# A change to a kernel

A Trainium2 kernel in Tile for eight cores. Each change is traced through the code before it is run; then its result is given, and at the end why.

## The inputs

From the reference program:

~~~python
kernel_name = 'mk_seq_preln_d1_jaxref_r4_d279df'
_drawn_inputs = setup_float32
def setup_float32(seed: int=0):
    np.random.seed(seed)
    _w = jnp.asarray
    def _L0_attn_setup():
        import jax, jax.numpy as jnp
        import numpy as np
        N_HEADS = 16
        def _rope_tables(C, d_head):
            i = jnp.arange(d_head // 2, dtype=jnp.float32)
            theta = jnp.power(10000.0, -2.0 * (i - 1.0) / d_head)
            ang = jnp.arange(C, dtype=jnp.float32)[:, None] * theta[None, :]
            return (jnp.cos(ang), jnp.sin(ang))
        def _rotate(t, cos, sin):
            te, to = (t[..., 0::2], t[..., 1::2])
            re = te * cos - to * sin
            ro = te * sin + to * cos
            return jnp.stack([re, ro], axis=-1).reshape(t.shape)
        key = jax.random.key(0)
        k1, k2, k3 = jax.random.split(key, 3)
        B, C, D = (2, 512, 256)
        x = jax.random.normal(k1, (B, C, D), dtype=jnp.float32)
        Wqkv = jax.random.normal(k2, (D, 3 * D), dtype=jnp.float32) * 0.02
        Wout = jax.random.normal(k3, (D, D), dtype=jnp.float32) * 0.02
        bout = jnp.zeros((D,), dtype=jnp.float32)
        return {'x': x, 'Wqkv': Wqkv, 'Wout': Wout, 'bout': bout}
    _L0_attn_in = _L0_attn_setup()
    def _L0_ffn_setup():
        import jax, jax.numpy as jnp
        import numpy as np
        D_MODEL = 256
        EXPERT_DIM = 128
        N_EXPERTS = 8
        TOP_K = 2
        def _sq_relu(h):
            return jnp.square(jax.nn.relu(h))
        key = jax.random.key(0)
        ks = jax.random.split(key, 6)
        s = 0.02
        x = jax.random.normal(ks[0], (2, 512, D_MODEL), dtype=jnp.float32)
        Ws1 = jax.random.normal(ks[1], (D_MODEL, EXPERT_DIM), dtype=jnp.float32) * s
        Ws2 = jax.random.normal(ks[2], (EXPERT_DIM, D_MODEL), dtype=jnp.float32) * s
        W1 = jax.random.normal(ks[3], (N_EXPERTS, D_MODEL, EXPERT_DIM), dtype=jnp.float32) * s
        W2 = jax.random.normal(ks[4], (N_EXPERTS, EXPERT_DIM, D_MODEL), dtype=jnp.float32) * s
        Wr = jax.random.normal(ks[5], (D_MODEL, N_EXPERTS), dtype=jnp.float32) * s
        return {'x': x, 'Ws1': Ws1, 'Ws2': Ws2, 'W1': W1, 'W2': W2, 'Wr': Wr}
    _L0_ffn_in = _L0_ffn_setup()
    _d = {'L0_attn_x': _L0_attn_in['x'], 'L0_attn_Wqkv': _L0_attn_in['Wqkv'], 'L0_attn_Wout': _L0_attn_in['Wout'], 'L0_attn_bout': _L0_attn_in['bout'], 'L0_ffn_Ws1': _L0_ffn_in['Ws1'], 'L0_ffn_Ws2': _L0_ffn_in['Ws2'], 'L0_ffn_W1': _L0_ffn_in['W1'], 'L0_ffn_W2': _L0_ffn_in['W2'], 'L0_ffn_Wr': _L0_ffn_in['Wr']}
    _x0 = _d['L0_attn_x']
    _d['L0_attn_x'] = jax.random.normal(jax.random.fold_in(jax.random.key(0), 1), (8, 1024, 256), dtype=_x0.dtype)
    del _x0
    return _d
def setup_float32(seed=0):
    import zlib
    import numpy as np
    out = dict(_drawn_inputs(seed))
    spreads = {'L0_attn_bout': (0.0, 0.1)}
    factors = {}
    for name, (base, spread) in spreads.items():
        noise = np.random.default_rng([zlib.crc32(name.encode()), seed]).standard_normal(out[name].shape)
        drawn = base * np.exp(spread * noise) if base else spread * noise
        out[name] = jnp.asarray(drawn.astype(out[name].dtype))
    for name, factor in factors.items():
        out[name] = (out[name] * factor).astype(out[name].dtype)
    return out
def setup_inputs():
    return {k: jnp.asarray(v).astype(jnp.bfloat16) for k, v in setup_float32(0).items()}
~~~

## The kernel

This version passes the check below.

~~~python
import ml_dtypes
import numpy as np
from concourse import mybir, bass
import concourse.tile as tile
AF = mybir.ActivationFunctionType
ALU = mybir.AluOpType
ET = mybir.EngineType
F32 = mybir.dt.float32
BF = mybir.dt.bfloat16
C, D, H, DH, E, F = 1024, 256, 16, 16, 8, 128
CORES = ("core_a", "core_b", "hbm")
CHUNKS = [(0, 2), (2, 2), (4, 2), (6, 1), (7, 1)]
STREAM = [(0, 0), (1, 0), (0, 1), (0, 2), (0, 3), (1, 1), (1, 2), (1, 3)] + [(c, g) for c in (2, 3, 4) for g in range(4)]
BIG = 1.0e30
EPS = 1e-5
def input_shard_spec():
    return {"L0_attn_x": (CORES, None, None)}
def _tables():
    i = np.arange(DH // 2, dtype=np.float32)
    theta = np.power(np.float32(10000.0), np.float32(-2.0) * (i - np.float32(1.0)) / np.float32(DH)).astype(np.float32)
    ang = (np.arange(C, dtype=np.float32)[:, None] * theta[None, :]).astype(np.float32)
    cos, sin = np.cos(ang.astype(np.float64)), np.sin(ang.astype(np.float64))
    cs = np.zeros((32, C), np.float32)
    for d in range(DH):
        cs[d] = cos[:, d // 2]
        cs[16 + d] = (-1.0 if d % 2 == 0 else 1.0) * sin[:, d // 2]
    cs = np.tile(cs, (4, 1))
    ident = np.eye(128, dtype=np.float32)
    perm = np.zeros((128, 128), np.float32)
    for b in range(4):
        for j in range(16):
            perm[32 * b + j, 32 * b + j] = 1.0
            perm[32 * b + (j ^ 1), 32 * b + 16 + j] = 1.0
    r = np.arange(128)
    dup = ((r[:, None] // 32 == r[None, :] // 32) & (r[:, None] % 16 == r[None, :] % 16)).astype(np.float32)
    sel = np.zeros((128, 8, 128), np.float32)
    for e in range(8):
        sel[e, e, :] = -BIG
    bf = ml_dtypes.bfloat16
    small = np.concatenate([ident, perm, dup], axis=1).astype(bf)
    return small, cs.astype(bf), sel.reshape(128, -1)[:8].astype(bf)
class Pair(list):
    pass
def _rounds(q0, nq):
    segs = [("d", kt, q0, nq) for kt in range(8)]
    segs += [("n", kt, max(q0, kt), q0 + nq - max(q0, kt)) for kt in range(q0 + nq)]
    rounds, cur, used = [], [], 0
    for s in segs:
        if used + s[3] > 4:
            rounds.append((cur, used * 128))
            cur, used = [], 0
        cur.append(s + (used * 128,))
        used += s[3]
    rounds.append((cur, used * 128))
    return rounds
def kernel(tc, ins, outs):
    nc = tc.nc
    out = outs[0]
    small_n, cs_n, sel_n = _tables()
    small_d = nc.inline_tensor(small_n)
    cs_d = nc.inline_tensor(cs_n)
    sel_d = nc.inline_tensor(sel_n)
    x_d = ins["L0_attn_x"]
    with (
        tc.tile_pool(name="const", bufs=1) as cp,
        tc.tile_pool(name="exps", bufs=16) as ep,
        tc.tile_pool(name="work", bufs=2) as wp,
        tc.tile_pool(name="dram", bufs=2, space=bass.MemoryType.DRAM) as dp_pool,
        tc.tile_pool(name="sc", bufs=3, space=bass.MemoryType.PSUM) as scp,
        tc.tile_pool(name="yb", bufs=1, space=bass.MemoryType.PSUM) as ybp,
        tc.tile_pool(name="ms", bufs=1, space=bass.MemoryType.PSUM) as msp,
        tc.manual_schedule(engines={ET.PE, ET.Activation, ET.DVE, ET.Pool}),
    ):
        x_sb = cp.tile([128, 8, D], BF, name="x_sb")
        xv = x_d[0].rearrange("(t p) d -> p t d", p=128)
        wqkv = cp.tile([128, 2, 3 * D], BF, name="wqkv")
        wv = ins["L0_attn_Wqkv"][:, :].rearrange("(k p) n -> p k n", p=128)
        small = cp.tile([128, 384], BF, name="small")
        cs = cp.tile([128, C], BF, name="cs")
        nc.sync.dma_start(out=x_sb[:, 0:2, :], in_=xv[:, 0:2, :])
        nc.scalar.dma_start(out=small[:], in_=small_d[:, :])
        nc.scalar.dma_start(out=wqkv[:], in_=wv)
        for t in range(1, 4):
            nc.sync.dma_start(out=x_sb[:, 2 * t:2 * t + 2, :], in_=xv[:, 2 * t:2 * t + 2, :])
        nc.sync.dma_start(out=cs[:], in_=cs_d[:, :])
        ident, perm, dup = small[:, 0:128], small[:, 128:256], small[:, 256:384]
        eps = cp.tile([128, 8], F32, name="eps")
        nc.vector.memset(eps[:], EPS)
        mhalf = cp.tile([128, 8], F32, name="mhalf")
        nc.vector.memset(mhalf[:], -0.5)
        warm = cp.tile([128, 8], F32, name="warm")
        nc.scalar.activation(warm[:], eps[:], AF.Exp)
        ones = cp.tile([1, 128], BF, name="ones")
        nc.vector.memset(ones[:], 1.0)
        pad1 = cp.tile([128, 64], BF, name="pad1")
        nc.vector.memset(pad1[:], 0.0)
        nc.vector.memset(pad1[:, 16:32], 1.0)
        nc.vector.memset(pad1[:, 48:64], 1.0)
        pad16 = cp.tile([128, 32], BF, name="pad16")
        nc.vector.memset(pad16[:], 1.0)
        warmp = cp.tile([128, 8], F32, name="warmp")
        nc.gpsimd.tensor_tensor(warmp[:, 0:1], eps[:, 0:1], mhalf[:, 0:1], op=ALU.pow)
        def mm4(o, w, rhs, start, stop):
            for r in range(4):
                nc.tensor.matmul(o[32 * r:32 * r + 32], w[:, 32 * r:32 * r + 32], rhs, start=start, stop=stop)
        def rstd_of(mv, n):
            ve = wp.tile([128, 8], F32, name="ve")
            nc.vector.tensor_scalar(ve[:, :n], mv[:, :n, 1], EPS, None, op0=ALU.add)
            rs = wp.tile([128, 8], F32, name="rs", bufs=4)
            nc.gpsimd.tensor_tensor(rs[:, :n], ve[:, :n], mhalf[:, :n], op=ALU.pow)
            return rs
        def stats(src, n):
            st = wp.tile([128, 2, 6], F32, name="st")
            mv = wp.tile([128, 2, 2], F32, name="mv", bufs=4)
            for j in range(n):
                nc.vector.bn_stats(st[:, j, :], src[:, j, :])
            for j in range(n):
                nc.vector.bn_aggr(mv[:, j, :], st[:, j, :])
            return mv, rstd_of(mv, n)
        def norm(src, n, mr=None, second=None):
            mv, rs = mr or stats(src, n)
            xn = wp.tile([128, 2, D], BF, name="xn", bufs=4)
            for j in range(n):
                (second if second is not None and j else nc.vector).tensor_scalar(xn[:, j, :], src[:, j, :], mv[:, j, 0:1], rs[:, j:j + 1], op0=ALU.subtract, op1=ALU.mult)
            return xn
        rawq = cp.tile([128, 4, C], BF, name="rawq")
        rawk = cp.tile([128, 4, C], BF, name="rawk")
        raws = (rawq, rawk)
        qp = cp.tile([128, 4, C], BF, name="qp")
        kp = cp.tile([128, 4, C], BF, name="kp")
        kd = cp.tile([128, 4, C], BF, name="kd")
        v = cp.tile([128, 8, H, 48], BF, name="v")
        xnT = cp.tile([128, 2, C], BF, name="xnT")
        kraw, qraw = rawk, rawq
        def misc():
            return msp.tile([128, 512], F32, name="mst", tag="ms")
        wqk = cp.tile([128, 2, 2, H, 32], BF, name="wqk")
        def prep_wqk():
            for s in range(2):
                for k in range(2):
                    src = wqkv[:, k, s * D + 64:(s + 1) * D].rearrange("p (h i two) -> p h i two", h=12, two=2)
                    dst = wqk[:, s, k, 4:].rearrange("p h (b i two) -> p h b i two", b=2, two=2)
                    nc.gpsimd.tensor_copy(dst[:, :, 0].rearrange("p h i two -> p h (i two)"), src.rearrange("p h i two -> p h (i two)"))
                    nc.gpsimd.tensor_copy(dst[:, :, 1, :, 0], src[:, :, :, 1])
                    nc.gpsimd.tensor_copy(dst[:, :, 1, :, 1], src[:, :, :, 0])
        def proj_mm(g, s, c0, n, ps):
            for k in range(2):
                for r in range(4):
                    h = 4 * g + r
                    w = wqkv[:, k, s * D + h * 16:s * D + h * 16 + 32] if g == 0 else wqk[:, s, k, h, :]
                    nc.tensor.matmul(ps[32 * r:32 * r + 32, :n], w, xnT[:, k, c0:c0 + n], start=k == 0, stop=k == 1)
        def proj(g, s, hf):
            sl = slice(hf * 512, (hf + 1) * 512)
            ps = misc()
            proj_mm(g, s, hf * 512, 512, ps)
            nc.vector.tensor_copy(raws[s][:, g, sl], ps[:])
            if g:
                nc.gpsimd.tensor_tensor((qp, kp)[s][:, g, sl], raws[s][:, g, sl], cs[:, sl], op=ALU.mult)
        def permute(g, s, c0, n):
            sl = slice(c0, c0 + n)
            ps = misc()
            mm4(ps[:, :n], perm, raws[s][:, g, sl], True, True)
            nc.vector.tensor_tensor((qp, kp)[s][:, g, sl], ps[:, :n], cs[:, sl], op=ALU.mult)
        def kdup(g, c0, n):
            sl = slice(c0, c0 + n)
            ps = misc()
            mm4(ps[:, :n], dup, kp[:, g, sl], True, True)
            nc.vector.tensor_copy(kd[:, g, sl], ps[:, :n])
        def vproj(t2):
            ps = misc()
            for j in range(2):
                t = t2 * 2 + j
                for k in range(2):
                    mm4(ps[:, j * 256:(j + 1) * 256], xnT[:, k, t * 128:(t + 1) * 128], wqkv[:, k, 2 * D:], k == 0, k == 1)
            nc.vector.tensor_copy(v[:, t2 * 2:t2 * 2 + 2, :, 16:32], ps[:].rearrange("p (t h d) -> p t h d", t=2, h=H))
        mr, xns = {}, {}
        def qstats(t):
            mr[t] = stats(x_sb[:, 2 * t:2 * t + 2, :], 2)
        def qnorm(t):
            xns[t] = norm(x_sb[:, 2 * t:2 * t + 2, :], 2, mr[t])
        def qT(t):
            xn = xns[t]
            tp = misc()
            tp = tp[:].bitcast(BF).rearrange("p (k t) -> p k t", k=4)
            for j in range(2):
                for k in range(2):
                    nc.tensor.transpose(tp[:, k, j * 128:(j + 1) * 128], xn[:, j, k * 128:(k + 1) * 128], ident)
            if t:
                nc.vector.tensor_copy(xnT[:, :, t * 256:(t + 1) * 256], tp[:, 0:2, :])
            else:
                nc.vector.tensor_copy(xnT[:, 0, 0:256], tp[:, 0, :])
                nc.scalar.copy(xnT[:, 1, 0:256], tp[:, 1, :])
        def qP(t):
            sl = slice(t * 256, (t + 1) * 256)
            if t == 0:
                ps = scp.tile([128, 2, 512], F32, name="sct", tag="sc")
                proj_mm(0, 1, 0, 256, ps[:, 0, :])
                proj_mm(0, 0, 0, 256, ps[:, 1, :])
                nc.vector.tensor_copy(rawk[:, 0, sl], ps[:, 0, 0:256])
                nc.scalar.copy(rawq[:, 0, sl], ps[:, 1, 0:256])
            else:
                ps = ybp.tile([128, 512], F32, name="ybt", tag="yb") if t < 3 else misc()
                proj_mm(0, 1, t * 256, 256, ps[:, 256:512])
                nc.vector.tensor_copy(rawk[:, 0, sl], ps[:, 256:512])
                if t == 1:
                    proj_mm(0, 0, t * 256, 256, ps[:, 0:256])
                    nc.vector.tensor_copy(rawq[:, 0, sl], ps[:, 0:256])
        qstats(0)
        qstats(1)
        qnorm(0)
        qT(0)
        qstats(2)
        qnorm(1)
        qP(0)
        qT(1)
        qstats(3)
        qnorm(2)
        wout = cp.tile([128, 2, 4, D], BF, name="wout")
        bout = cp.tile([1, D], BF, name="bout")
        w1 = cp.tile([128, 9, 2, F], BF, name="w1")
        w2 = cp.tile([128, 9, D], BF, name="w2")
        wr = cp.tile([128, 2, E], BF, name="wr")
        sel = cp.tile([8, 8, F], BF, name="sel")
        def late_loads():
            for r, j in [(r, j) for r in range(4) for j in range(2)]:
                nc.sync.dma_start(out=wout[32 * r + 16 * j:32 * r + 16 * j + 16, j, :, :], in_=ins["L0_attn_Wout"][:, :].rearrange("(g q p) n -> q p g n", g=4, q=4)[r])
            nc.sync.dma_start(out=boutb[:], in_=ins["L0_attn_bout"][:].rearrange("(a n) -> a n", a=1).partition_broadcast(128))
            nc.sync.dma_start(out=bout[:], in_=ins["L0_attn_bout"][:].rearrange("(a n) -> a n", a=1))
            nc.sync.dma_start(out=wr[:], in_=ins["L0_ffn_Wr"][:, :].rearrange("(k p) e -> p k e", p=128))
            nc.sync.dma_start(out=sel[:], in_=sel_d[:, :].rearrange("p (e f) -> p e f", e=8))
            nc.sync.dma_start(out=w1[:, 0], in_=ins["L0_ffn_Ws1"][:, :].rearrange("(k p) f -> p k f", p=128))
            for e in range(8):
                nc.sync.dma_start(out=w1[:, 1 + e], in_=ins["L0_ffn_W1"][e].rearrange("(k p) f -> p k f", p=128))
            nc.sync.dma_start(out=w2[:, 0], in_=ins["L0_ffn_Ws2"][:, :])
            nc.sync.dma_start(out=w2[:, 1:], in_=ins["L0_ffn_W2"][:, :, :].rearrange("e p d -> p e d"))
        xb = cp.tile([128, 7, D], F32, name="xb")
        boutb = cp.tile([128, D], BF, name="boutb")
        def add_bias(t):
            nc.gpsimd.tensor_tensor(xb[:, t, :], x_sb[:, t, :], boutb[:], op=ALU.add)
        def memsets():
            nc.gpsimd.memset(v[:, :, :, 0:16], 0.0)
            nc.gpsimd.memset(v[:, :, :, 32:48], 0.0)
            nc.gpsimd.memset(wout[:], 0.0)
            prep_wqk()
            late_loads()
        P = lambda *a: lambda: proj(*a)
        jobs = [
            [lambda: qP(1), lambda: qT(2), lambda: qnorm(3)],
            [lambda: qP(2), lambda: qT(3), memsets],
            [lambda: qP(3)],
            [lambda: permute(0, 1, 0, 512)],
            [lambda: permute(0, 0, 0, 512)],
            [lambda: kdup(0, 0, 512)],
            [lambda: vproj(0)],
            [lambda: vproj(1)],
            [P(1, 1, 0)],
            [P(1, 0, 0)],
            [P(1, 1, 1)],
            [lambda: kdup(1, 0, 512)],
        ]
        for g in (2, 3):
            jobs += [[P(g, 1, 0)], [P(g, 0, 0)], [P(g, 1, 1)], [lambda g=g: kdup(g, 0, 512)]]
        jobs += [[P(0, 0, 1)], [lambda: permute(0, 0, 512, 512)], [lambda: permute(0, 1, 512, 512)], [lambda: kdup(0, 512, 512)]]
        for g in range(1, 4):
            jobs += [[P(g, 0, 1)], [lambda g=g: kdup(g, 512, 512)]]
        jobs += [[lambda: vproj(2)], [lambda: vproj(3)]]
        for t in range(7):
            jobs[8 + 2 * t].append(lambda t=t: add_bias(t))
        yn = cp.tile([128, 5, 4, 128], BF, name="yn")
        def scores(g, rnd):
            segs, used = rnd
            sc = [scp.tile([128, 2, 512], F32, name="sct", tag="sc") for _ in range(2)]
            for kind, kt, qt, n, c0 in segs:
                for r in range(4):
                    if kind == "d":
                        ks, qs, p = kraw, qraw, slice(32 * r, 32 * r + 16)
                    else:
                        ks, qs, p = kd, qp, slice(32 * r, 32 * r + 32)
                    nc.tensor.matmul(sc[r // 2][:, r % 2, c0:c0 + n * 128], ks[p, g, kt * 128:(kt + 1) * 128], qs[p, g, qt * 128:(qt + n) * 128], start=True, stop=True)
            ets = []
            for i in range(2):
                et = ep.tile([128, 2, 512], BF, name="et", tag="et")
                nc.scalar.activation(et[:, :, :used], sc[i][:, :, :used], AF.Exp, scale=0.25)
                for kind, kt, qt, n, c0 in segs:
                    if kind == "n" and kt == qt:
                        a = et[:, :, c0:c0 + 128]
                        nc.gpsimd.affine_select(out=a, in_=a, pattern=[[0, 2], [1, 128]], compare_op=ALU.is_ge, fill=0.0, base=0, channel_multiplier=-1)
                ets.append(et)
            return ets
        seen = set()
        dq = []
        def accumulate(c, g, rnd, ets, yb, last):
            q0, nq = CHUNKS[c]
            segs, used = rnd
            parts = [(kind, kt, qt + i - q0, c0 + i * 128) for kind, kt, qt, n, c0 in segs for i in range(n)]
            for m, (kind, kt, j, c0) in enumerate(parts):
                for r in range(4):
                    rhs = ets[r // 2][:, r % 2, c0:c0 + 128]
                    a = 16 - 16 * j
                    if kind == "d":
                        lhs = (pad1[:, 32:64] if j else pad1[:, 16:48]) if nq == 2 else pad16[:]
                    else:
                        lhs = v[:, kt, 4 * g + r, a:a + 32]
                    st = (c, g, r) not in seen
                    seen.add((c, g, r))
                    o0 = 128 if kind == "d" else 0
                    nc.tensor.matmul(yb[32 * r:32 * r + 32, o0:o0 + 128], lhs, rhs, start=st, stop=last and m == len(parts) - 1, skip_group_check=True)
        recs = {}
        def early_rec(c, g, yb):
            recs[c, g] = wp.tile([128, 128], F32, name="rec")
            dq.append(lambda: nc.vector.reciprocal(recs[c, g][:], yb[:, 128:256]))
        def finish(c, g, yb):
            if (c, g) in recs:
                while dq:
                    dq.pop(0)()
                nc.vector.tensor_tensor(yn[:, c, g, :], yb[:, 0:128], recs[c, g][:], op=ALU.mult)
                return
            ys = wp.tile([128, 256], F32, name="ys")
            rec = wp.tile([128, 128], F32, name="rec0")
            nc.vector.tensor_copy(ys[:], yb[:, 0:256])
            def norm_part():
                nc.vector.reciprocal(rec[:], ys[:, 128:256])
                nc.vector.tensor_tensor(yn[:, c, g, :], ys[:, 0:128], rec[:], op=ALU.mult)
            dq.append(norm_part)
        def post(c):
            q0, nq = CHUNKS[c]
            tail = c == len(CHUNKS) - 1
            S = {}
            n = nq * 128
            def j_wout():
                S["x1"] = wp.tile([128, 2, D], F32, name="x1")
                ps = misc()
                for j in range(nq):
                    o = ps[:, j * 256:(j + 1) * 256]
                    for g in range(4):
                        mm4(o, yn[:, c, g, :], wout[:, j, g, :], g == 0, g == 3)
                nc.vector.tensor_tensor(S["x1"][:, :nq, :].rearrange("p t d -> p (t d)"), ps[:, :nq * 256], xb[:, q0:q0 + nq, :].rearrange("p t d -> p (t d)"), op=ALU.add)
                S["mr"] = stats(S["x1"], nq)
            def j_xn():
                S["xn"] = norm(S["x1"], nq, S["mr"])
            def j_xT():
                S["xT"] = wp.tile([128, 2, 256], BF, name="xT")
                ps = misc()[:].bitcast(BF).rearrange("p (k t) -> p k t", k=4)
                for j in range(nq):
                    for k in range(2):
                        nc.tensor.transpose(ps[:, k, j * 128:(j + 1) * 128], S["xn"][:, j, k * 128:(k + 1) * 128], ident)
                nc.vector.tensor_copy(S["xT"][:, :, :n], ps[:, 0:2, :n])
            def j_route():
                ps = misc()
                for j in range(nq):
                    for k in range(2):
                        nc.tensor.matmul(ps[:, j * 8:(j + 1) * 8], S["xT"][:, k, j * 128:(j + 1) * 128], wr[:, k, :], start=k == 0, stop=k == 1)
                lg = wp.tile([128, 2, 8], F32, name="lg")
                nc.vector.tensor_copy(lg[:, :nq, :].rearrange("p a b -> p (a b)"), ps[:, :nq * 8])
                mx = wp.tile([128, 2, 8], F32, name="mx")
                dd = wp.tile([128, 2], F32, name="dd")
                ee = wp.tile([128, 2], F32, name="ee")
                np1 = wp.tile([128, 2], F32, name="np1")
                nm = wp.tile([128, 2, 9], BF, name="sm")
                nc.gpsimd.memset(nm[:, :, 0:1], 1.0)
                for j in range(nq):
                    nc.vector.max(mx[:, j, :], lg[:, j, :])
                nc.vector.tensor_tensor(dd[:, :nq], mx[:, :nq, 1], mx[:, :nq, 0], op=ALU.subtract)
                nc.scalar.activation(ee[:, :nq], dd[:, :nq], AF.Exp)
                S["rt"] = lg, mx, ee, np1, nm
            def j_nm():
                lg, mx, ee, np1, nm = S["rt"]
                nc.vector.tensor_scalar(np1[:, :nq], ee[:, :nq], 1.0, 1.0, op0=ALU.add, op1=ALU.is_le)
                for j in range(nq):
                    nc.vector.tensor_scalar(nm[:, j, 1:9], lg[:, j, :], mx[:, j, 0:1], np1[:, j:j + 1], op0=ALU.is_ge, op1=ALU.mult)
                S["nm"] = nm
            def j_mask():
                ps = misc()[:].bitcast(BF)
                for j in range(nq):
                    nc.tensor.transpose(ps[0:9, j * 128:(j + 1) * 128], S["nm"][:, j, :], ident)
                mT = wp.tile([9, 256], BF, name="mT9")
                nc.vector.tensor_copy(mT[:, :n], ps[0:9, :n])
                md = dp_pool.tile([9, n], BF, name="md")
                nc.sync.dma_start(out=md[:, :], in_=mT[:, :n])
                S["mb"] = wp.tile([128, 9, 256], BF, name="mb", bufs=1)
                nc.sync.dma_start(out=S["mb"][:, :, :n], in_=md[:, :].rearrange("e t -> (e t)").rearrange("(a n) -> a n", a=1).partition_broadcast(128).rearrange("p a (e t) -> p (a e) t", e=9))
            def j_up(e0):
                if e0 == 0:
                    S["h"] = wp.tile([128, 9, 256], BF, name="h")
                ps = misc()
                ne = min(2 // nq, 9 - e0)
                for i in range(ne):
                    for k in range(2):
                        mm4(ps[:, i * n:(i + 1) * n], w1[:, e0 + i, k, :], S["xT"][:, k, :n], k == 0, k == 1)
                r = wp.tile([128, 512], BF, name="r")
                rv = r[:, :ne * n].rearrange("p (e t) -> p e t", e=ne)
                nc.vector.scalar_tensor_tensor(rv, ps[:, :ne * n].rearrange("p (e t) -> p e t", e=ne), 0.0, S["mb"][:, e0:e0 + ne, :n], op0=ALU.max, op1=ALU.mult)
                nc.gpsimd.tensor_tensor(S["h"][:, e0:e0 + ne, :n], rv, rv, op=ALU.mult)
            def j_down(j, part):
                if j == 0 and part == 0:
                    S["o"] = cp.tile([128, nq, D], BF, name=f"o{q0}")
                if part == 0:
                    S["dp"] = misc()
                ps = S["dp"]
                for e in ((0, 1, 2, 3, 4), (5, 6, 7, 8))[part]:
                    mm4(ps[:, 0:256], S["h"][:, e, j * 128:(j + 1) * 128], w2[:, e, :], e == 0, e == 8)
                if part == 1:
                    nc.vector.tensor_tensor(S["o"][:, j, :], ps[:, 0:256], S["x1"][:, j, :], op=ALU.add)
            def j_send():
                ev = cp.tile([128, 8, nq, D], BF, name=f"ev{q0}")
                with tc.collective(replica_groups=[list(range(8))], shared_outs=[ev[:]], sems=1) as cc:
                    (recv,) = cc.sems
                    inc = cc.remote_dma_broadcast_einops(ev[:].rearrange("p r t d -> p r (t d)"), S["o"][:].rearrange("p t d -> p (t d)"), remote_sem=recv, repeat="R p f -> S p R f")
                    cc.wait_inc(recv, inc, acquire=[ev[:]])
                ov = out.rearrange("r (t p) d -> p r t d", p=128)
                for j in range(nq):
                    if tail:
                        nc.sync.dma_start(out=ov[:, 0:4, q0 + j, :], in_=ev[:, 0:4, j, :])
                        nc.scalar.dma_start(out=ov[:, 4:8, q0 + j, :], in_=ev[:, 4:8, j, :])
                    else:
                        nc.sync.dma_start(out=ov[:, :, q0 + j, :], in_=ev[:, :, j, :])
            def j_tail_wout_a():
                S["ps"] = ps = misc()
                nc.tensor.matmul(ps[:, 0:256], ident, x_sb[:, q0, :], start=True, stop=False)
                nc.tensor.matmul(ps[:, 0:256], ones[0:1, :], bout[:, :], start=False, stop=False)
                for g in range(3):
                    nc.tensor.matmul(ps[:, 0:256], yn[:, c, g, :], wout[:, 0, g, :], start=False, stop=False)
            def j_tail():
                x1 = S["ps"][:, 0:256]
                nc.tensor.matmul(x1, yn[:, c, 3, :], wout[:, 0, 3, :], start=False, stop=True)
                st = wp.tile([128, 2, 6], F32, name="st")
                mv = wp.tile([128, 2, 2], F32, name="mv", bufs=4)
                nc.vector.bn_stats(st[:, 0, :], x1)
                nc.vector.bn_aggr(mv[:, 0, :], st[:, 0, :])
                xc = wp.tile([128, 2, D], BF, name="xn", bufs=4)
                nc.vector.tensor_scalar(xc[:, 0, :], x1, mv[:, 0, 0:1], None, op0=ALU.subtract)
                rs = rstd_of(mv, 1)
                hps = [scp.tile([128, 2, 512], F32, name="sct", tag="sc") for _ in range(3)]
                tp = hps[0][:, 1, :].bitcast(BF)
                for k in range(2):
                    nc.tensor.transpose(tp[:, k * 128:(k + 1) * 128], xc[:, 0, k * 128:(k + 1) * 128], ident)
                xT = wp.tile([128, 2, 256], BF, name="xT")
                nc.vector.tensor_copy(xT[:, :, 0:128], tp[:, 0:256].rearrange("p (k t) -> p k t", k=2))
                r2 = wp.tile([128, 2], F32, name="r2")
                lp = hps[1][:, 1, 0:8]
                for k in range(2):
                    nc.tensor.matmul(lp, xT[:, k, 0:128], wr[:, k, :], start=k == 0, stop=k == 1)
                mx = wp.tile([128, 2, 8], F32, name="mx")
                dd = wp.tile([128, 2], F32, name="dd")
                ee = wp.tile([128, 2], F32, name="ee")
                np1 = wp.tile([128, 2], F32, name="np1")
                nm = wp.tile([128, 2, 8], BF, name="nm")
                nc.vector.max(mx[:, 0, :], lp)
                nc.vector.tensor_scalar(dd[:, 0:1], mx[:, 0, 1:2], mx[:, 0, 0:1], rs[:, 0:1], op0=ALU.subtract, op1=ALU.mult)
                nc.scalar.activation(ee[:, 0:1], dd[:, 0:1], AF.Exp)
                nc.vector.tensor_scalar(np1[:, 0:1], ee[:, 0:1], 1.0, 1.0, op0=ALU.add, op1=ALU.is_gt)
                nc.vector.tensor_scalar(nm[:, 0, :], lp, mx[:, 0, 0:1], np1[:, 0:1], op0=ALU.is_lt, op1=ALU.max)
                nc.vector.tensor_tensor(r2[:, 0:1], rs[:, 0:1], rs[:, 0:1], op=ALU.mult)
                def up(e):
                    o = hps[e // 4][:, 0, (e % 4) * 128:(e % 4 + 1) * 128]
                    for k in range(2):
                        nc.tensor.matmul(o, w1[:, e, k, :], xT[:, k, :128], start=k == 0 and e % 4 == 0, stop=False, skip_group_check=True)
                def mask(e):
                    o = hps[e // 4][:, 0, (e % 4) * 128:(e % 4 + 1) * 128]
                    nc.tensor.matmul(o, sel[:, e - 1, :], mT[:, :128], start=False, stop=True, skip_group_check=True)
                h = wp.tile([128, 9, 256], BF, name="h")
                for e in range(7):
                    up(e)
                mp = hps[2][:, 1, :].bitcast(BF)
                nc.tensor.transpose(mp[0:8, 0:128], nm[:, 0, :], ident)
                mT = wp.tile([8, 256], BF, name="mT")
                nc.vector.tensor_copy(mT[:, :128], mp[0:8, :128])
                up(7)
                up(8)
                for e in range(1, 4):
                    mask(e)
                for e in range(4, 9):
                    mask(e)
                r = wp.tile([128, 9 * 128], BF, name="r9")
                rv = r[:].rearrange("p (e t) -> p e t", e=9)
                nc.vector.tensor_scalar(r[:, 0:256], hps[0][:, 0, 0:256], 0.0, None, op0=ALU.max)
                nc.scalar.activation(r[:, 256:512], hps[0][:, 0, 256:512], AF.Relu)
                nc.vector.tensor_tensor(h[:, 0:2, :128], rv[:, 0:2], rv[:, 0:2], op=ALU.mult)
                nc.scalar.activation(r[:, 512:1024], hps[1][:, 0, :], AF.Relu)
                nc.vector.tensor_tensor(h[:, 2:4, :128], rv[:, 2:4], rv[:, 2:4], op=ALU.mult)
                nc.vector.tensor_scalar(r[:, 1024:1152], hps[2][:, 0, 0:128], 0.0, None, op0=ALU.max)
                nc.vector.tensor_tensor(h[:, 4:9, :128], rv[:, 4:9], rv[:, 4:9], op=ALU.mult)
                dp = ybp.tile([128, 512], F32, name="ybt", tag="yb")
                for e in range(9):
                    nc.tensor.matmul(dp[:, 0:256], h[:, e, 0:128], w2[:, e, :], start=e == 0, stop=e == 8)
                S["o"] = cp.tile([128, nq, D], BF, name=f"o{q0}")
                x1s = wp.tile([128, 256], F32, name="x1s")
                nc.scalar.copy(x1s[:], x1)
                nc.vector.scalar_tensor_tensor(S["o"][:, 0, :], dp[:, 0:256], r2[:, 0:1], x1s[:], op0=ALU.mult, op1=ALU.add)
                j_send()
            if tail:
                return j_tail_wout_a, j_tail
            js = [[j_wout], [], [j_xn], [j_xT], [j_route], [], [j_nm], [j_mask], [], [], []]
            js += [Pair([lambda e=e: j_up(e)]) for e in range(0, 9, 2 // nq)]
            js += [Pair([lambda j=j, p=p: j_down(j, p)]) for j in range(nq) for p in range(2)]
            js += [[j_send]]
            return js
        avseq = []
        for c, g in STREAM:
            rs = _rounds(*CHUNKS[c])
            for i, rnd in enumerate(rs):
                avseq.append((c, g, i, rnd, i == 0, i == len(rs) - 1))
        first = [a for a in avseq if a[1] == 0 and a[0] < 2]
        dens = [a for a in first if a[2] < 4]
        scseq = dens + [a for a in first if a not in dens] + [a for a in avseq if a not in first]
        ybs, done = {}, {}
        LAST = len(CHUNKS) - 1
        tail_jobs = post(LAST)
        def drain():
            c, g, i, rnd, fst, last = avseq.pop(0)
            if fst:
                ybs[c, g] = ybp.tile([128, 512], F32, name="ybt", tag="yb")
            accumulate(c, g, rnd, done[c, g, i][1], ybs[c, g], last)
            if (c, g) == (LAST, 3) and i == 2 * CHUNKS[c][1] - 1:
                early_rec(c, g, ybs[c, g])
            if last:
                finish(c, g, ybs[c, g])
                if c == LAST and g == 2:
                    dq.append(lambda: jobs.append([tail_jobs[0]]))
                elif g == 3 and c < LAST:
                    dq.append(lambda: jobs.extend(post(c)))
        def ready(n):
            return avseq and avseq[0][:3] in done and done[avseq[0][:3]][0] <= n - 2
        def left(n):
            return sum(1 for s in scseq[n:] if s[0] == scseq[n][0])
        for n, (c, g, i, rnd, fst, last) in enumerate(scseq):
            done[c, g, i] = (n, scores(g, rnd))
            todo = jobs.pop(0) if jobs else []
            if c >= 3 and isinstance(todo, Pair) and jobs and isinstance(jobs[0], Pair):
                todo = todo + jobs.pop(0)
            for j in todo[:-1]:
                j()
            if ready(n):
                drain()
            for j in todo[-1:]:
                j()
            if ready(n - 1):
                drain()
            if dq:
                dq.pop(0)()
        while jobs or dq:
            if jobs:
                for j in jobs.pop(0):
                    j()
            if dq:
                dq.pop(0)()
        while avseq:
            drain()
            while dq:
                dq.pop(0)()
        while jobs:
            for j in jobs.pop(0):
                j()
        tail_jobs[1]()
~~~

## The check

Each version is built for the chip and then run in the instruction-level simulator with its race detector on. The run must end, and the outputs must be finite and agree with the reference within bounds. A version can fail by a data race, a semaphore race, a deadlock, NaN or inf, wrong values, a read of memory that it has not written, or a refusal by the build. The simulator fills memory that was never written with NaN and refuses most reads of bytes that still belong to an earlier tile. Tile gives a tile its slot at its first write; tiles of one tag take their slots in the order in which the code first writes them, while other ready work may be reordered; a deadlock over slots is found when the kernel is built. The race detector takes semaphore waits and drains, with what follows from them, as order. Queue order serves between TensorE's matmuls and transposes, except in the row-tile case below; on another engine it does not order a compute instruction's write after an earlier compute instruction's read, whatever the distance. It also counts as data races, when nothing orders them, two engines on one PSUM bank and 32-partition quadrant, reads included; two matmuls from different row tiles of one tiling mode into one bank and quadrant; and two Pool instructions in which different Q7 cores both read or both write the same 16 partitions, the cores being counted from each operand's start partition. A wait on an engine's compute instruction covers its earlier compute instructions. Most reads of SBUF or PSUM bytes last written under another tensor's name are refused, padding included.

## Change 1, to the kernel above

~~~diff
--- before.py
+++ after.py
@@ -39,8 +39,6 @@
     bf = ml_dtypes.bfloat16
     small = np.concatenate([ident, perm, dup], axis=1).astype(bf)
     return small, cs.astype(bf), sel.reshape(128, -1)[:8].astype(bf)
-class Pair(list):
-    pass
 def _rounds(q0, nq):
     segs = [("d", kt, q0, nq) for kt in range(8)]
     segs += [("n", kt, max(q0, kt), q0 + nq - max(q0, kt)) for kt in range(q0 + nq)]
@@ -119,7 +117,7 @@
             return mv, rstd_of(mv, n)
         def norm(src, n, mr=None, second=None):
             mv, rs = mr or stats(src, n)
-            xn = wp.tile([128, 2, D], BF, name="xn", bufs=4)
+            xn = wp.tile([128, 2, D], BF, name="xn", bufs=3)
             for j in range(n):
                 (second if second is not None and j else nc.vector).tensor_scalar(xn[:, j, :], src[:, j, :], mv[:, j, 0:1], rs[:, j:j + 1], op0=ALU.subtract, op1=ALU.mult)
             return xn
@@ -288,7 +286,7 @@
                 ets.append(et)
             return ets
         seen = set()
-        dq = []
+        dq, chain = [], []
         def accumulate(c, g, rnd, ets, yb, last):
             q0, nq = CHUNKS[c]
             segs, used = rnd
@@ -327,15 +325,15 @@
             tail = c == len(CHUNKS) - 1
             S = {}
             n = nq * 128
-            def j_wout():
-                S["x1"] = wp.tile([128, 2, D], F32, name="x1")
+            def j_wout(j):
+                if j == 0:
+                    S["x1"] = wp.tile([128, 2, D], F32, name="x1")
                 ps = misc()
-                for j in range(nq):
-                    o = ps[:, j * 256:(j + 1) * 256]
-                    for g in range(4):
-                        mm4(o, yn[:, c, g, :], wout[:, j, g, :], g == 0, g == 3)
-                nc.vector.tensor_tensor(S["x1"][:, :nq, :].rearrange("p t d -> p (t d)"), ps[:, :nq * 256], xb[:, q0:q0 + nq, :].rearrange("p t d -> p (t d)"), op=ALU.add)
-                S["mr"] = stats(S["x1"], nq)
+                for g in range(4):
+                    mm4(ps[:, 0:256], yn[:, c, g, :], wout[:, j, g, :], g == 0, g == 3)
+                nc.vector.tensor_tensor(S["x1"][:, j, :], ps[:, 0:256], xb[:, q0 + j, :], op=ALU.add)
+                if j == nq - 1:
+                    S["mr"] = stats(S["x1"], nq)
             def j_xn():
                 S["xn"] = norm(S["x1"], nq, S["mr"])
             def j_xT():
@@ -377,7 +375,7 @@
                 nc.vector.tensor_copy(mT[:, :n], ps[0:9, :n])
                 md = dp_pool.tile([9, n], BF, name="md")
                 nc.sync.dma_start(out=md[:, :], in_=mT[:, :n])
-                S["mb"] = wp.tile([128, 9, 256], BF, name="mb", bufs=1)
+                S["mb"] = wp.tile([128, 9, 256], BF, name="mb")
                 nc.sync.dma_start(out=S["mb"][:, :, :n], in_=md[:, :].rearrange("e t -> (e t)").rearrange("(a n) -> a n", a=1).partition_broadcast(128).rearrange("p a (e t) -> p (a e) t", e=9))
             def j_up(e0):
                 if e0 == 0:
@@ -427,17 +425,19 @@
                 mv = wp.tile([128, 2, 2], F32, name="mv", bufs=4)
                 nc.vector.bn_stats(st[:, 0, :], x1)
                 nc.vector.bn_aggr(mv[:, 0, :], st[:, 0, :])
-                xc = wp.tile([128, 2, D], BF, name="xn", bufs=4)
+                xc = wp.tile([128, 2, D], BF, name="xn", bufs=3)
                 nc.vector.tensor_scalar(xc[:, 0, :], x1, mv[:, 0, 0:1], None, op0=ALU.subtract)
                 rs = rstd_of(mv, 1)
-                hps = [scp.tile([128, 2, 512], F32, name="sct", tag="sc") for _ in range(3)]
-                tp = hps[0][:, 1, :].bitcast(BF)
+                tpt = ybp.tile([128, 512], F32, name="ybt", tag="yb")
+                tp = tpt[:].bitcast(BF)
                 for k in range(2):
                     nc.tensor.transpose(tp[:, k * 128:(k + 1) * 128], xc[:, 0, k * 128:(k + 1) * 128], ident)
                 xT = wp.tile([128, 2, 256], BF, name="xT")
                 nc.vector.tensor_copy(xT[:, :, 0:128], tp[:, 0:256].rearrange("p (k t) -> p k t", k=2))
                 r2 = wp.tile([128, 2], F32, name="r2")
-                lp = hps[1][:, 1, 0:8]
+                nc.vector.tensor_tensor(r2[:, 0:1], rs[:, 0:1], rs[:, 0:1], op=ALU.mult)
+                lpt = ybp.tile([128, 512], F32, name="ybt", tag="yb")
+                lp = lpt[:, 0:8]
                 for k in range(2):
                     nc.tensor.matmul(lp, xT[:, k, 0:128], wr[:, k, :], start=k == 0, stop=k == 1)
                 mx = wp.tile([128, 2, 8], F32, name="mx")
@@ -450,39 +450,39 @@
                 nc.scalar.activation(ee[:, 0:1], dd[:, 0:1], AF.Exp)
                 nc.vector.tensor_scalar(np1[:, 0:1], ee[:, 0:1], 1.0, 1.0, op0=ALU.add, op1=ALU.is_gt)
                 nc.vector.tensor_scalar(nm[:, 0, :], lp, mx[:, 0, 0:1], np1[:, 0:1], op0=ALU.is_lt, op1=ALU.max)
-                nc.vector.tensor_tensor(r2[:, 0:1], rs[:, 0:1], rs[:, 0:1], op=ALU.mult)
+                hps = [scp.tile([128, 2, 512], F32, name="sct", tag="sc") for _ in range(3)]
                 def up(e):
                     o = hps[e // 4][:, 0, (e % 4) * 128:(e % 4 + 1) * 128]
                     for k in range(2):
-                        nc.tensor.matmul(o, w1[:, e, k, :], xT[:, k, :128], start=k == 0 and e % 4 == 0, stop=False, skip_group_check=True)
+                        nc.tensor.matmul(o, w1[:, e, k, :], xT[:, k, :128], start=k == 0 and e % 4 == 0, stop=e == 0 and k == 1, skip_group_check=True)
                 def mask(e):
                     o = hps[e // 4][:, 0, (e % 4) * 128:(e % 4 + 1) * 128]
                     nc.tensor.matmul(o, sel[:, e - 1, :], mT[:, :128], start=False, stop=True, skip_group_check=True)
-                h = wp.tile([128, 9, 256], BF, name="h")
-                for e in range(7):
+                for e in (8, 0, 1, 2, 3, 4):
                     up(e)
                 mp = hps[2][:, 1, :].bitcast(BF)
                 nc.tensor.transpose(mp[0:8, 0:128], nm[:, 0, :], ident)
                 mT = wp.tile([8, 256], BF, name="mT")
                 nc.vector.tensor_copy(mT[:, :128], mp[0:8, :128])
-                up(7)
-                up(8)
-                for e in range(1, 4):
+                for e in (5, 6, 7):
+                    up(e)
+                for e in range(1, 9):
                     mask(e)
-                for e in range(4, 9):
-                    mask(e)
-                r = wp.tile([128, 9 * 128], BF, name="r9")
-                rv = r[:].rearrange("p (e t) -> p e t", e=9)
-                nc.vector.tensor_scalar(r[:, 0:256], hps[0][:, 0, 0:256], 0.0, None, op0=ALU.max)
-                nc.scalar.activation(r[:, 256:512], hps[0][:, 0, 256:512], AF.Relu)
-                nc.vector.tensor_tensor(h[:, 0:2, :128], rv[:, 0:2], rv[:, 0:2], op=ALU.mult)
-                nc.scalar.activation(r[:, 512:1024], hps[1][:, 0, :], AF.Relu)
-                nc.vector.tensor_tensor(h[:, 2:4, :128], rv[:, 2:4], rv[:, 2:4], op=ALU.mult)
-                nc.vector.tensor_scalar(r[:, 1024:1152], hps[2][:, 0, 0:128], 0.0, None, op0=ALU.max)
-                nc.vector.tensor_tensor(h[:, 4:9, :128], rv[:, 4:9], rv[:, 4:9], op=ALU.mult)
+                r0 = wp.tile([128, 512], BF, name="r")
+                r1 = wp.tile([128, 512], BF, name="r")
+                r8 = wp.tile([128, 128], BF, name="r8", bufs=1)
+                h0 = wp.tile([128, 4, 128], BF, name="h0", bufs=1)
+                h1 = wp.tile([128, 4, 128], BF, name="h1", bufs=1)
+                h8 = wp.tile([128, 1, 128], BF, name="h8", bufs=1)
+                nc.scalar.activation(r0[:], hps[0][:, 0, :], AF.Relu)
+                nc.vector.tensor_scalar(r1[:], hps[1][:, 0, :], 0.0, None, op0=ALU.max)
+                nc.scalar.activation(r8[:], hps[2][:, 0, 0:128], AF.Relu)
+                nc.vector.tensor_tensor(h0[:].rearrange("p e t -> p (e t)"), r0[:], r0[:], op=ALU.mult)
+                nc.vector.tensor_tensor(h1[:].rearrange("p e t -> p (e t)"), r1[:], r1[:], op=ALU.mult)
+                nc.vector.tensor_tensor(h8[:, 0, :], r8[:], r8[:], op=ALU.mult)
                 dp = ybp.tile([128, 512], F32, name="ybt", tag="yb")
                 for e in range(9):
-                    nc.tensor.matmul(dp[:, 0:256], h[:, e, 0:128], w2[:, e, :], start=e == 0, stop=e == 8)
+                    nc.tensor.matmul(dp[:, 0:256], (h0, h1, h8)[e // 4][:, e % 4, :], w2[:, e, :], start=e == 0, stop=e == 8)
                 S["o"] = cp.tile([128, nq, D], BF, name=f"o{q0}")
                 x1s = wp.tile([128, 256], F32, name="x1s")
                 nc.scalar.copy(x1s[:], x1)
@@ -490,11 +490,10 @@
                 j_send()
             if tail:
                 return j_tail_wout_a, j_tail
-            js = [[j_wout], [], [j_xn], [j_xT], [j_route], [], [j_nm], [j_mask], [], [], []]
-            js += [Pair([lambda e=e: j_up(e)]) for e in range(0, 9, 2 // nq)]
-            js += [Pair([lambda j=j, p=p: j_down(j, p)]) for j in range(nq) for p in range(2)]
-            js += [[j_send]]
-            return js
+            ws = [lambda e=e: j_up(e) for e in range(0, 9, 2 // nq)]
+            ws += [lambda j=j, p=p: j_down(j, p) for j in range(nq) for p in range(2)]
+            ws += [j_send]
+            return [lambda j=j: j_wout(j) for j in range(nq)] + [None, j_xn, j_xT, j_route, None, j_nm, j_mask, None, None, lambda: jobs.extend([w] for w in ws)]
         avseq = []
         for c, g in STREAM:
             rs = _rounds(*CHUNKS[c])
@@ -516,39 +515,30 @@
             if last:
                 finish(c, g, ybs[c, g])
                 if c == LAST and g == 2:
-                    dq.append(lambda: jobs.append([tail_jobs[0]]))
+                    dq.append(lambda: chain.append(tail_jobs[0]))
                 elif g == 3 and c < LAST:
-                    dq.append(lambda: jobs.extend(post(c)))
+                    dq.append(lambda: chain.extend(post(c)))
         def ready(n):
             return avseq and avseq[0][:3] in done and done[avseq[0][:3]][0] <= n - 2
-        def left(n):
-            return sum(1 for s in scseq[n:] if s[0] == scseq[n][0])
+        def step(mid):
+            todo = list(jobs.pop(0)) if jobs else []
+            for j in todo[:-1]:
+                j()
+            link = chain.pop(0) if chain else None
+            if link:
+                link()
+            mid()
+            for j in todo[-1:]:
+                j()
         for n, (c, g, i, rnd, fst, last) in enumerate(scseq):
             done[c, g, i] = (n, scores(g, rnd))
-            todo = jobs.pop(0) if jobs else []
-            if c >= 3 and isinstance(todo, Pair) and jobs and isinstance(jobs[0], Pair):
-                todo = todo + jobs.pop(0)
-            for j in todo[:-1]:
-                j()
-            if ready(n):
-                drain()
-            for j in todo[-1:]:
-                j()
+            step(lambda: ready(n) and drain())
             if ready(n - 1):
                 drain()
             if dq:
                 dq.pop(0)()
-        while jobs or dq:
-            if jobs:
-                for j in jobs.pop(0):
-                    j()
+        while jobs or chain or dq or avseq:
+            step(lambda: avseq and drain())
             if dq:
                 dq.pop(0)()
-        while avseq:
-            drain()
-            while dq:
-                dq.pop(0)()
-        while jobs:
-            for j in jobs.pop(0):
-                j()
         tail_jobs[1]()
~~~

### Trace

1. Hunks in order.
- `Pair` is removed.
- Tag `xn` goes from 4 slots to 3, here and in the tail.
- A second queue `chain` joins `dq`.
- `j_wout` is split by `j`, one `ms` tile per trip.
- Tag `mb` goes from 1 slot to 2.
- In the tail, the transposes and router logits move from `hps` to two `yb` tiles. `hps` (tag `sc`, 3 slots) is taken later.
- The expert order becomes 8, 0..4, then 5..7. `r9` and `h` become `r0`, `r1`, `r8`, `h0`, `h1`, `h8`.
- `post` returns a flat list of links (with `None` entries), whose last link extends `jobs` with up, down and send.
- The main loop uses `step`, which runs one `jobs` entry and one `chain` link per trip. The tail's first half goes to `chain`.

2. Tail PSUM. `up(8)` is first in `hps[2][:, 0]` with `start` at k=0. `up(0)` starts the bank of `hps[0]`, and `up(4)` comes before 5, 6 and 7 in that of `hps[1]`. The flag is `start=k == 0 and e % 4 == 0`, so one clearing matmul opens each bank and the rest overwrite or add, as the Trainium skill's PSUM page states for `first_mm`. The transpose `mp` uses `hps[2][:, 1, :]`, the other 2 KiB bank. Masks 1..8 come after all the ups. This closes.

3. Tail `yb`. With one slot, `tpt` is last read by the copy to `xT`, `lpt` by the `nm` tensor_scalar, and `dp` follows. Each earlier reader stands before the next first write, and the `up` matmuls between them do not need the slot. `(h0, h1, h8)[e // 4][:, e % 4, :]` gives h8[:, 0] for e=8, with shapes [128,128]. The `r` tag holds r0 and r1 in its two slots. This closes.

4. Space. `mb` gains 4608 bytes per partition and `xn` loses 1024. `r9` in two slots (4608) leaves. r8, h0, h1 and h8 add 256+1024+1024+256. The growth is about 1.5 KiB, so no sum is needed.

5. `xn` with 3 slots. At the start the order is `qnorm(0)`, `qT(0)`, `qnorm(1)`, `qT(1)`, `qnorm(2)`, then `qP(1)`, `qT(2)`, `qnorm(3)`. The fourth tile needs xn(0), last read in `qT(0)`, which is far earlier. This closes.

6. `ms` has `bufs=1`. Which tiles stay live across steps? `j_down` does: `if part == 0: S["dp"] = misc()`, and part 1 writes the same tile with e = 5..8 in the next `jobs` entry. `j_tail_wout_a` also holds `S["ps"]` until `j_tail`. In the old code both kinds sat in one FIFO, so no other `misc()` could come between the two halves. Now a link runs inside `step` before `todo[-1:]`. Can a link call `misc()` between the halves? The loop has to be counted.

7. Rounds per group from `_rounds`, in 128-column units with at most 4 per round:
- chunk 0: 16 dense + 3 gives 5;
- chunk 1: 16 + 7 gives 6;
- chunk 2: 16 + 11 gives 7;
- chunk 3: 8 + 7 gives 4;
- chunk 4: 8 + 8 gives 4.
By `STREAM`, avseq indices are (0,0) 0-4, (1,0) 5-10, (0,1) 11-15, (0,2) 16-20, (0,3) 21-25, (1,1) 26-31, (1,2) 32-37, (1,3) 38-43. Chunk 2 is 44-71, chunk 3 72-87, chunk 4 88-103.

8. Drains. `scseq` moves the dense rounds of (1,0) ahead, so (0,0,4) is scored at n=8 and (1,0,0..3) at n=4..7.
- n=2..5 drain indices 0..3; index 4 waits for n=10, where 5 also drains.
- n=11 drains 6 and 7, n=12 drains 8 and 9 (9 was scored at 9, and `ready(11)` asks <= 9).
- n=13 drains 10, and 11 fails `ready(12)`, since 11 > 10.
- From n=14 on, each step drains index n-3 only: `ready(n)` accepts it and `ready(n-1)` rejects n-2.
So index 25 drains at n=28 and index 43 at n=46.

9. `dq`. Other finishes add one `norm_part`, popped at the end of the same step, so it is empty at n=28. There it gets `norm_part` and the `chain.extend`. The first is popped at the end of 28, the second at the end of 29. Chunk 0's links run from n=30: wout 30 and 31, None 32, xn 33, xT 34, route 35, None 36, nm 37, mask 38, None 39 and 40, extend 41. The 32 base jobs were popped at 0..31, so `jobs` is empty at 32.

10. At n=41 `todo` was popped before the link, so chunk 0's work starts at 42. With nq=2 it is 9 ups at 42..50, then `j_down(0,0)` at 51, `j_down(0,1)` at 52, `j_down(1,0)` at 53, `j_down(1,1)` at 54, and send at 55.

11. Chunk 1: index 43 drains at 46, `norm_part` is popped at 46, the extend at 47. Its links are wout 48 and 49, None 50, xn 51, xT 52, route 53. At step 52 the link is `j_xT`, and the pending job is `j_down(0,1)`.

12. Step 52 in code order: `link()` calls `j_xT`, whose `misc()` tile is first written by `nc.tensor.transpose`. Only afterwards does `for j in todo[-1:]` issue `mm4(ps[:, 0:256], ...)` into the older `S["dp"]` tile, and then the DVE add that reads it. The one `ms` slot still belongs to `S["dp"]`. The transpose needs its release, which needs the part-1 matmuls and the add. PE is under `tc.manual_schedule(engines={ET.PE, ...})`, so those matmuls stand behind the transpose. Could they be moved ahead? PE is named there, and the Trainium skill's TensorE page has matmuls start and complete in program order. The wait closes on itself.

13. The tail gives a second instance. Index 87 drains at n=90, so chunk 3's links run 92..102 and its ups start at 103. (4,2) ends with index 99 at n=102, and `tail_jobs[0]` enters `chain` at the end of 103. The next `step` takes `S["ps"]` through `misc()`, while remaining `j_up` and `j_down` jobs still call `misc()` before `tail_jobs[1]()` frees it. PE would stop there as well.

14. Weighing. The tail's banks, `yb` order and slot counts close. The first fault met is step 52, fixed by Python order on every schedule: a one-slot PSUM tag requested while its open tile still awaits writes behind it on the same engine. The second, in the tail, is of the same kind. The forecast is a slot deadlock found at build.

Verdict before the run: it deadlocks (chance of passing: 3 in 100).

### Result

The version deadlocked.

~~~text
concourse.bass_interp.DeadlockException: Deadlock detected!
Tile mst_2476 (needed by I-2477, InstMatmult from kernel.py::344) is waiting for a slot of tag 'ms' of pool 'ms' (bufs=1); all of that tag's slots are held by mst_2440.
If the tiles on a line above must be live at the same time, raise bufs= for their tag or give some of them another tag.
Core 0, ins I-2478, InstMatmult from kernel.py::344 deadlocked waiting for instruction I-2477, InstMatmult from kernel.py::344 to start in instruction I-2478
Core 0, ins I-2479, InstMatmult from kernel.py::344 deadlocked waiting for instruction I-2478, InstMatmult from kernel.py::344 to start in instruction I-2479
Core 0, ins I-2481, InstTensorCopy from kernel.py::345 deadlocked waiting for instruction I-2478, InstMatmult from kernel.py::344 to complete in instruction I-2481
Core 0, ins I-2481, InstTensorCopy from kernel.py::345 deadlocked waiting for instruction I-2480, InstMatmult from kernel.py::344 to complete in instruction I-2481
Core 0, ins I-2481, InstTensorCopy from kernel.py::345 deadlocked waiting for instruction I-2479, InstMatmult 
~~~

## Trying a fix

Step 12 found it: `mst_2476` is the `ms` tile of `j_xT`, needed by transpose I-2477, and `mst_2440` is the open `S["dp"]`. Both halves must share one job. Step 13's slip is mended too: `tail_jobs[0]` must enter `jobs` behind the last link.

~~~diff
--- before.py
+++ after.py
@@ -492,5 +492,5 @@
                 return j_tail_wout_a, j_tail
             ws = [lambda e=e: j_up(e) for e in range(0, 9, 2 // nq)]
-            ws += [lambda j=j, p=p: j_down(j, p) for j in range(nq) for p in range(2)]
+            ws += [lambda j=j: (j_down(j, 0), j_down(j, 1)) for j in range(nq)]
             ws += [j_send]
             return [lambda j=j: j_wout(j) for j in range(nq)] + [None, j_xn, j_xT, j_route, None, j_nm, j_mask, None, None, lambda: jobs.extend([w] for w in ws)]
@@ -516,5 +516,5 @@
                 finish(c, g, ybs[c, g])
                 if c == LAST and g == 2:
-                    dq.append(lambda: chain.append(tail_jobs[0]))
+                    dq.append(lambda: chain.append(lambda: jobs.append([tail_jobs[0]])))
                 elif g == 3 and c < LAST:
                     dq.append(lambda: chain.extend(post(c)))
~~~

Every other `ms` tile is then written and read within one call, and `S["ps"]` is taken after the last `j_down`. Chunk 0 sends at n=53; the chain still ends chunk 3 at 102, so the two-slot tags `x1`, `xT`, `h` and `mb` free in time. No tile grows. Left over is a fault hidden behind the deadlock. Chance of passing: 87 in 100.

The patched version passed the check.

The run bears out both edits together; neither ran alone, SBUF fitted, and the patched version was not run on a chip. The patch cures the deadlock and keeps both queues. It gives up the break between the halves of `j_down`, where a `drain()` or link could stand. "Both halves must share one job" is too strong: `step` could instead hold back `link()` while `S["dp"]` is open. "must enter `jobs`" is too: a call of `tail_jobs[0]` after the loop's last `misc()` user also serves.

## Why change 1 failed

The rule is in the check: tiles of one tag are first written in the order in which the code writes them. With `bufs=1`, the first write of the next `ms` tile waits for the last use of the open one. In step 52 that first write is the transpose of `j_xT`, and the remaining matmuls into `S["dp"]` stand behind it in PE's fixed order, so neither can start. In the kernel before the change both halves sat adjacent in the one `jobs` FIFO, and `tail_jobs[0]` joined that FIFO last, so no `misc()` came between.

On a chip. The build stops while the instructions are being ordered, so no program exists and nothing reaches a chip.

The trace in hindsight. The forecast of a slot deadlock was right, and step 12 decided it. The trip counts of steps 7 to 11 hold on recounting. Step 4's "so no sum is needed" does not follow from a growth of 1.5 KiB: by count the tiles then fill about 207 of 208 KiB, so only the sum shows that they fit. The second fault, in step 13, is correct on paper: `tail_jobs[0]` would take `S["ps"]` at the first trip after n=103, ahead of the remaining ups of chunk 3. No run showed it, because the build stopped at the first fault. The patched version lacks it: `tail_jobs[0]` joins `jobs` only after chunk 3's last link has run, behind all of chunk 3's work.

To carry over. When a change moves work from one job queue to two that interleave, list each tile of a one-slot tag kept open across jobs, and check by trip count whether the other queue writes a new tile of that tag before the open tile's last writes and reads. It deadlocks if one of those then cannot run before that first write, as when it stands behind it on an engine whose order is fixed.
